# A change to a kernel

A Trainium2 kernel in Tile for eight cores. Each change is traced through the code before it is run; then its result is given, and at the end why.

## The inputs

From the reference program:

~~~python
kernel_name = 'mk_decoder_preln_d1_seqx_r8_ae37d6'
~~~

The reference program's inputs, by name, type and shape, before any split over the cores:

~~~text
x: bfloat16 [32, 64, 512]
ctx_4096: bfloat16 [32, 64, 512]
L0_attn_qkv_w: bfloat16 [12288, 512]
L0_attn_out_w: bfloat16 [512, 4096]
L0_attn_gate_w: bfloat16 [4096, 512]
L0_attn_norm_w: bfloat16 [4096]
L0_xattn_Wq: bfloat16 [64, 64]
L0_xattn_bq: bfloat16 [64]
L0_xattn_Wk: bfloat16 [64, 64]
L0_xattn_bk: bfloat16 [64]
L0_xattn_Wv: bfloat16 [64, 64]
L0_xattn_bv: bfloat16 [64]
L0_ffn_identity: bfloat16 [512, 512]
~~~

## The kernel

This version passes the check below.

~~~python
from contextlib import ExitStack
import ml_dtypes
import numpy as np
import concourse.bass as bass
import concourse.tile as tile
from concourse import mybir
BF = mybir.dt.bfloat16
F32 = mybir.dt.float32
ALU = mybir.AluOpType
ACT = mybir.ActivationFunctionType
AX = mybir.AxisListType
GROUPS = [list(range(8))]
ALL = ("core_a", "core_b", "hbm")
NJ = 4
NH = 4
def input_shard_spec():
    return {
        "L0_attn_qkv_w": (ALL, None),
        "L0_attn_gate_w": (ALL, None),
        "L0_attn_out_w": (None, ALL),
        "L0_attn_norm_w": (ALL,),
    }
def _constants():
    heads, layer, n_layers = 32, 1, 32
    base = 1.0 / 2.0 ** (8.0 / heads)
    factor = 1.0 - layer / (n_layers - 1 + 1e-5) + 1e-5
    slope = base ** (np.arange(heads) + 1.0) * factor
    p = np.arange(128)
    same = (p[:, None] // 64) == (p[None, :] // 64)
    diff = p[None, :] - p[:, None]
    keep = same & (diff >= 0)
    mask = np.where(keep[None], np.exp(-slope[:, None, None] * np.maximum(diff, 0)[None]), 0.0)
    mask = mask.reshape(8, NH, 128, 128).transpose(0, 2, 1, 3).reshape(8, 128, NH * 128)
    ident = np.eye(128)
    sel = np.zeros((128, 4, 128))
    for t in range(4):
        for c in range(16):
            sel[c::16, t, 4 * c + t] = 1.0
            sel[c::16, t, 64 + 4 * c + t] = 1.0
    twice = np.zeros((128, 128))
    twice[:64] = np.concatenate([np.eye(64), np.eye(64)], axis=1)
    common = np.concatenate([ident, sel.reshape(128, 512), twice], axis=1)
    return mask.astype(ml_dtypes.bfloat16), common.astype(ml_dtypes.bfloat16)
def kernel(tc, ins, outs):
    nc = tc.nc
    mask_np, common_np = _constants()
    mask_d = nc.inline_tensor(mask_np, name="decay_mask")
    common_d = nc.inline_tensor(common_np, name="ident_sel")
    x, ctx = ins["x"], ins["ctx_4096"]
    qkvw, gw, ow = ins["L0_attn_qkv_w"], ins["L0_attn_gate_w"], ins["L0_attn_out_w"]
    with ExitStack() as es:
        P = es.enter_context(tc.sbuf_pool(name="const", bufs=1))
        W = es.enter_context(tc.sbuf_pool(name="work", bufs=3))
        S = es.enter_context(tc.sbuf_pool(name="small", bufs=4))
        PS = es.enter_context(tc.psum_pool(name="psum", bufs=2))
        es.enter_context(nc.allow_non_contiguous_dma(reason="small parameter vectors"))
        ET = mybir.EngineType
        es.enter_context(tc.manual_schedule(engines={ET.PE, ET.Activation, ET.DVE, ET.SP}))
        common = P.tile([128, 768], BF, name="common")
        ident = common[:, 0:128]
        sel = common[:, 128:640].rearrange("p (t c) -> p t c", t=4)
        twice = common[:, 640:768]
        ctxs = P.tile([128, 4, 512], BF, name="ctxs")
        wqk = P.tile([128, 3, 128], BF, name="wqk")
        bqk = P.tile([128, 3], BF, name="bqk")
        uf = P.tile([128, 1], F32, name="uf")
        bvf = P.tile([128, 1], F32, name="bvf")
        xs = [P.tile([128, 4, 512], BF, name=f"xs{j}") for j in range(NJ)]
        xT = [P.tile([128, 4, 4, 128], BF, name=f"xT{j}") for j in range(NJ)]
        wqkT = P.tile([128, 4, 4, 256], BF, name="wqkT")
        wvT = P.tile([128, 4, 512], BF, name="wvT")
        gT = P.tile([128, 4, 512], BF, name="gT")
        oT = P.tile([128, 4, 512], BF, name="oT")
        STP = [P.tile([128, 4, 128], BF, name=f"oS{i}") for i in range(NH)]
        iT = P.tile([128, 4, 4, 128], BF, name="iT")
        idn = xs[0]
        nw = P.tile([128, 4], BF, name="nw")
        nwf = P.tile([128, 4], F32, name="nwf")
        mask = P.tile([128, 4, 128], BF, name="mask")
        xres = P.tile([128, 3, 512], BF, name="xres")
        ones = P.tile([128, 128], BF, name="ones")
        mhalf = P.tile([128, 4], F32, name="mhalf")
        epst = P.tile([128, 1], F32, name="epst")
        amat = P.tile([128, 128], BF, name="amat")
        wvp = P.tile([128, 128], BF, name="wvp")
        wvH = P.tile([128, 2, 128], BF, name="wvH")
        wvD = P.tile([128, 128], BF, name="wvD")
        PT = [P.tile([128, 4, 4, 128], BF, name=f"PT{j}") for j in range(NJ)]
        xresb = P.tile([128, 512], F32, name="xresb")
        recv01 = P.tile([128, 514], BF, name="recv01")
        recv2 = P.tile([128, 514], BF, name="recv2")
        recv3 = P.tile([128, 2056], BF, name="recv3")
        gath01 = P.tile([128, 8, 512], BF, name="gath01")
        gath2 = P.tile([64, 8, 512], BF, name="gath2")
        gath3 = [P.tile([64, 8, 256], BF, name=f"gath3{h}") for h in range(2)]
        res01 = P.tile([128, 512], BF, name="res01")
        res2 = P.tile([128, 512], BF, name="res2")
        res3 = [P.tile([128, 256], BF, name=f"res3{h}") for h in range(2)]
        part = {}
        scr = P.tile([128, 1], F32, name="scr")
        warm = P.tile([128, 512], BF, name="warm")
        xv = x.rearrange("(j t h) c f -> j (h c) t f", j=4, t=4, h=2)
        nc.sync.dma_start(out=xs[0][:, 0], in_=xv[0][:, 0])
        nc.scalar.dma_start(out=xs[0][:, 1], in_=xv[0][:, 1])
        nc.gpsimd.dma_start(out=common[:, 0:128], in_=common_d[:, 0:128])
        nc.scalar.dma_start(out=xs[0][:, 2:4], in_=xv[0][:, 2:4])
        nc.vector.memset(warm[:], 0.0)
        nc.vector.memset(wqk[:], 0.0)
        nc.vector.memset(bqk[:], 0.0)
        nc.vector.memset(mhalf[:], -0.5)
        nc.vector.memset(epst[:], 1e-5)
        nc.vector.memset(ones[:], 1.0)
        nc.vector.memset(wvD[:], 0.0)
        nc.vector.memset(wvH[:], 0.0)
        nc.vector.memset(ctxs[64:128], 0.0)
        nc.scalar.dma_start(out=wqk[0:64, 0, 0:64], in_=ins["L0_xattn_Wq"][:, :])
        nc.scalar.dma_start(out=wqk[0:64, 1, 0:64], in_=ins["L0_xattn_Wk"][:, :])
        nc.scalar.activation(out=nwf[:, 0:1], in_=mhalf[:, 0:1], func=ACT.Silu)
        def ctx_of(p):
            return ctx.rearrange("(j r) c f -> r c j f", j=4)[bass.ds(p, 1)].rearrange("o c j f -> (o c) j f")
        gpid = nc.gpsimd.partition_id()
        nc.gpsimd.dma_start(out=bqk[0:64, 0:1], in_=ins["L0_xattn_bq"].rearrange("(p o) -> p o", o=1))
        nc.gpsimd.dma_start(out=ctxs[0:64, 0:2], in_=ctx_of(gpid)[:, 0:2])
        for i in range(NH):
            nc.sync.dma_start_transpose(out=wvT[:, :, i * 128:(i + 1) * 128],
                                        in_=qkvw[i * 384 + 256:i * 384 + 384, :])
        for i in range(NH):
            nc.sync.dma_start_transpose(out=wqkT[:, :, i, :], in_=qkvw[i * 384:i * 384 + 256, :])
        pid = nc.sync.partition_id()
        nc.sync.dma_start(out=xs[1][:], in_=xv[1])
        nc.sync.dma_start(out=mask[:], in_=mask_d[bass.ds(pid, 1), :, :].rearrange("o p (i n) -> (o p) i n", i=4))
        nc.sync.dma_start(out=wqk[0:64, 2, 0:64], in_=ins["L0_xattn_Wv"][:, :])
        nc.sync.dma_start(out=bqk[0:64, 2:3], in_=ins["L0_xattn_bv"].rearrange("(p o) -> p o", o=1))
        nc.sync.dma_start(out=ctxs[0:64, 2:4], in_=ctx_of(pid)[:, 2:4])
        nc.sync.dma_start_transpose(out=gT[:], in_=gw[:, :])
        nc.sync.dma_start(out=common[:, 128:768], in_=common_d[:, 128:768])
        nc.sync.dma_start(out=xs[2][:], in_=xv[2])
        nc.sync.dma_start(out=nw[:], in_=ins["L0_attn_norm_w"].rearrange("(i p) -> p i", p=128))
        nc.sync.dma_start(out=xs[3][:], in_=xv[3])
        nc.sync.dma_start_transpose(out=oT[:], in_=ow[:, :])
        def late_loads():
            nc.sync.dma_start(out=idn[:], in_=ins["L0_ffn_identity"].rearrange("(b p) k -> p b k", p=128))
            xrv = x.rearrange("(j r) c f -> r c j f", j=4)[bass.ds(pid, 1)].rearrange("o c j f -> (o c) j f")
            nc.sync.dma_start(out=xres[64:128, 0, :], in_=xrv[:, 1])
            nc.sync.dma_start(out=xres[0:64, 0, :], in_=xrv[:, 0])
            nc.sync.dma_start(out=xres[0:64, 1:3, :], in_=xrv[:, 2:4])
            nc.sync.dma_start(out=xres[64:128, 1, :], in_=warm[64:128, :])
            nc.sync.dma_start(out=xres[64:128, 2, :], in_=xrv[:, 3])
            nc.sync.dma_start(out=recv2[64:128, 0:512], in_=warm[64:128, :])
            nc.vector.memset(recv2[64:128, 512:514], 0.0)
        def warm_up(n, tag="mm", bufs=4):
            ps = PS.tile([128, 512], F32, name="pw", tag=tag, bufs=bufs)
            for k in range(n):
                nc.tensor.matmul(ps[:], lhsT=warm[:, 0:128], rhs=warm[:], start=k == 0, stop=k == n - 1)
        def rstd_of(var_ap, n, p, eps, scale, tag):
            t = S.tile([p, n], F32, name=f"ve_{tag}", tag=f"ve_{tag}")
            nc.vector.tensor_scalar(out=t[:], in0=var_ap, scalar1=scale, scalar2=eps, op0=ALU.mult, op1=ALU.add)
            r = S.tile([p, n], F32, name=f"rs_{tag}", tag=f"rs_{tag}")
            nc.gpsimd.tensor_tensor(out=r[:], in0=t[:], in1=mhalf[0:p, 0:n], op=ALU.pow)
            return r
        def rstd_act(var_ap, scale, tag):
            sd = S.tile([128, 1], F32, name=f"sd_{tag}", tag=f"sd_{tag}")
            nc.scalar.activation(out=sd[:], in_=var_ap, func=ACT.Sqrt, scale=scale, bias=epst[:])
            r = S.tile([128, 1], F32, name=f"rc_{tag}", tag=f"rc_{tag}")
            nc.vector.reciprocal(out=r[:], in_=sd[:])
            return r
        lnr = {}
        lst = {}
        def ln_stat(j, t):
            if t == 0:
                lst[j] = S.tile([128, 4, 6], F32, name="st4", bufs=2)
            nc.vector.bn_stats(out=lst[j][:, t, :], in_=xs[j][:, t, :])
            if t == 3:
                mv = S.tile([128, 4, 2], F32, name="mv4")
                for u in range(4):
                    nc.vector.bn_aggr(out=mv[:, u, :], in_=lst[j][:, u, :])
                r = rstd_of(mv[:, :, 1], 4, 128, 1e-5, 1.0, "x4")
                for u in range(4):
                    lnr[j, u] = (mv[:, u, 0:1], r[:, u:u + 1])
        hst, hmv = {}, {}
        def ln_bn(t):
            hst[t] = S.tile([128, 6], F32, name="st", tag="st1")
            nc.vector.bn_stats(out=hst[t][:], in_=xs[0][:, t, :])
        def ln_aggr(t):
            hmv[t] = S.tile([128, 2], F32, name="mv", tag="mv1")
            nc.vector.bn_aggr(out=hmv[t][:], in_=hst[t][:])
        def ln_rstd(t):
            r = rstd_of(hmv[t][:, 1:2], 1, 128, 1e-5, 1.0, "x1")
            lnr[0, t] = (hmv[t][:, 0:1], r[:])
        def ln_apply(j, t, dst):
            m, r = lnr[j, t]
            (nc.gpsimd if j > 1 else nc.vector).tensor_scalar(out=dst, in0=xs[j][:, t, :], scalar1=m, scalar2=r, op0=ALU.subtract, op1=ALU.mult)
        xnh = {}
        def ln_norm(t):
            xnh[t] = W.tile([128, 512], BF, name="xn", bufs=4)
            ln_apply(0, t, xnh[t][:])
        def ln_head(t):
            xn = xnh[t]
            ps = PS.tile([128, 4, 128], BF, name="pxT", tag="sa", bufs=2)
            for k in range(4):
                nc.tensor.transpose(ps[:, k, :], xn[:, k * 128:(k + 1) * 128], ident)
            for sl in ((slice(0, 2), slice(2, 4)) if t < 2 else (slice(0, 4),)):
                nc.scalar.copy(out=xT[0][:, t, sl], in_=ps[:, sl])
        xn4 = {}
        def ln_rows(j, t):
            if t == 0:
                xn4[j] = W.tile([128, 4, 512], BF, name="xn4", bufs=2)
            ln_apply(j, t, xn4[j][:, t, :])
            if t == 3:
                nc.sync.dma_start_transpose(out=xT[j][:].rearrange("p t k n -> p (t k) n"),
                                            in_=xn4[j][:].rearrange("p t f -> p (t f)"))
        def xattn_setup():
            tp = PS.tile([128, 130], F32, name="tp", tag="p2", bufs=2)
            nc.tensor.matmul(tp[:, 0:128], lhsT=wqk[:, 0, :], rhs=wqk[:, 1, :], start=True, stop=True)
            nc.tensor.matmul(tp[:, 128:129], lhsT=wqk[:, 1, :], rhs=bqk[:, 0:1], start=True, stop=True)
            nc.scalar.copy(out=amat[:], in_=tp[:, 0:128])
            nc.scalar.copy(out=uf[:], in_=tp[:, 128:129])
        def xattn_setup1():
            tp = PS.tile([128, 128], F32, name="tp1", tag="p2", bufs=2)
            nc.tensor.matmul(tp[:], lhsT=wqk[:, 2, :], rhs=ident, start=True, stop=True)
            nc.vector.tensor_copy(out=wvp[:], in_=tp[:])
        def xattn_setup2():
            tp = PS.tile([128, 132], F32, name="tp2", tag="p2", bufs=2)
            nc.tensor.matmul(tp[:, 0:64], lhsT=twice, rhs=wvp[:, 0:64], start=True, stop=True)
            nc.tensor.matmul(tp[:, 64:65], lhsT=twice, rhs=bqk[:, 2:3], start=True, stop=True)
            for h in range(2):
                nc.vector.tensor_copy(out=wvD[h * 64:(h + 1) * 64, h * 64:(h + 1) * 64], in_=tp[h * 64:(h + 1) * 64, 0:64])
                nc.vector.tensor_copy(out=wvH[h * 64:(h + 1) * 64, h, 0:64], in_=tp[h * 64:(h + 1) * 64, 0:64])
            nc.vector.tensor_copy(out=bvf[:], in_=tp[:, 64:65])
        qk, prob = {}, {}
        def xattn_qk(j):
            q = W.tile([128, 512], BF, name="xq", bufs=3)
            ps = PS.tile([128, 512], F32, name="pqk", tag="p2", bufs=2)
            nc.tensor.matmul(ps[:], lhsT=amat[:], rhs=ctxs[:, j, :], start=True, stop=True)
            nc.vector.tensor_scalar(out=q[:], in0=ps[:], scalar1=uf[:], scalar2=None, op0=ALU.add)
            qk[j] = q
        def xattn_r(j, t):
            q = qk[j]
            if t == 0:
                prob[j] = (W.tile([128, 4, 512], BF, name="prob", tag="prob", bufs=2),
                           S.tile([128, 4], F32, name="psums"), S.tile([128, 4], F32, name="nmax"))
            pr, sm, nm = prob[j]
            ps = PS.tile([128, 512], F32, name="pR", tag="p2", bufs=2)
            nc.tensor.matmul(ps[:], lhsT=q[:, t * 128:(t + 1) * 128], rhs=ctxs[:, j, :], start=True, stop=True)
            nc.vector.tensor_reduce(out=nm[:, t:t + 1], in_=ps[:], axis=AX.X, op=ALU.max, negate=True)
            if t:
                xattn_scale(j, t - 1)
            nc.scalar.activation(out=pr[:, t, :], in_=ps[:], func=ACT.Exp, bias=nm[:, t:t + 1], accum_out=sm[:, t:t + 1])
        def xattn_scale(j, t):
            pr, sm, nm = prob[j]
            rc = S.tile([128, 1], F32, name="prec")
            nc.vector.reciprocal(out=rc[:], in_=sm[:, t:t + 1])
            nc.vector.tensor_scalar(out=pr[:, t, :], in0=pr[:, t, :], scalar1=rc[:], scalar2=None, op0=ALU.mult)
            if j < 3 and t == 3:
                nc.sync.dma_start_transpose(out=PT[j][:].rearrange("p t k n -> p (t k) n"),
                                            in_=pr[:].rearrange("p t f -> p (t f)"))
        def prob_transpose(j, t, copy=nc.vector.tensor_copy):
            ps = PS.tile([128, 4, 128], BF, name="pPT", tag="sa", bufs=2)
            for k in range(4):
                nc.tensor.transpose(ps[:, k, :], prob[j][0][:, t, k * 128:(k + 1) * 128], ident)
            copy(out=PT[j][:, t], in_=ps[:])
        qT, kT, gS, vS, GT, SQ, ST = {}, {}, {}, {}, {}, {}, {}
        def proj(j, lhs, func, scale, tag):
            ps = PS.tile([128, 512], F32, name="pj", tag="mm", bufs=4)
            for kk in range(4):
                nc.tensor.matmul(ps[:], lhsT=lhs[:, kk, :], rhs=xT[j][:, :, kk, :], start=kk == 0, stop=kk == 3)
            o = W.tile([128, 512], BF, name=f"o{tag}", tag=f"o{tag}", bufs=4)
            nc.scalar.activation(out=o[:], in_=ps[:], func=func, scale=scale)
            return o
        def unit_qk(j, i):
            qT[j, i] = proj(j, wqkT[:, :, i, 0:128], ACT.Silu, 1.0, "q")
            for f, a in side.get((j, f"M{i}"), ()):
                f(*a)
            kT[j, i] = proj(j, wqkT[:, :, i, 128:256], ACT.Silu, 1.0, "k")
        def unit_g(j, i):
            gS[j, i] = proj(j, gT[:, :, i * 128:(i + 1) * 128], ACT.Tanh, 0.5, "g")
        psV = {}
        def v_half(j, t, h, ks=range(4)):
            if h == 0 and 0 in ks:
                psV[j, t] = PS.tile([128, 512], F32, name="pv", tag="mm", bufs=4)
            sl = slice(h * 256, (h + 1) * 256)
            for kk in ks:
                nc.tensor.matmul(psV[j, t][:, sl], lhsT=xT[j][:, t, kk, :], rhs=wvT[:, kk, sl], start=kk == 0, stop=kk == 3)
            if h == 1:
                v_done(j, t)
        def unit_v(j, t):
            psV[j, t] = PS.tile([128, 512], F32, name="pv", tag="mm", bufs=4)
            for kk in range(4):
                nc.tensor.matmul(psV[j, t][:], lhsT=xT[j][:, t, kk, :], rhs=wvT[:, kk, :], start=kk == 0, stop=kk == 3)
            v_done(j, t)
        def v_done(j, t):
            ps = psV[j, t]
            o = W.tile([128, 512], BF, name="ov", bufs=7)
            nc.scalar.activation(out=o[:], in_=ps[:], func=ACT.Silu)
            vS[j, t] = o
        def unit_s(j, i):
            ps = PS.tile([128, 4, 128], F32, name="pS", tag="sa")
            for t in range(4):
                sl = slice(t * 128, (t + 1) * 128)
                nc.tensor.matmul(ps[:, t, :], lhsT=kT[j, i][:, sl], rhs=qT[j, i][:, sl], start=True, stop=True)
            o = STP[i]
            nc.vector.tensor_tensor(out=o[:], in0=ps[:], in1=mask[:, i:i + 1, :].to_broadcast([128, 4, 128]), op=ALU.mult)
            ST[j, i] = o
        def unit_s4(j):
            for a in (0, 2):
                ps = PS.tile([128, 2, 4, 64], F32, name="pS4", tag="sa", bufs=2)
                s4[a] = ps
                for i in (a, a + 1):
                    for t in range(4):
                        for h in range(2):
                            sl = slice(t * 128 + 64 * h, t * 128 + 64 * h + 64)
                            nc.tensor.matmul(ps[64 * h:64 * h + 64, i - a, t, :], lhsT=kT[j, i][:, sl], rhs=qT[j, i][:, sl],
                                             start=True, stop=True)
        def mask4(j, i):
            for h in range(2):
                sl = slice(64 * h, 64 * h + 64)
                nc.vector.tensor_tensor(out=STP[i][sl, :, sl], in0=s4[i // 2 * 2][sl, i % 2],
                                        in1=mask[sl, i:i + 1, sl].to_broadcast([64, 4, 64]), op=ALU.mult)
            ST[j, i] = STP[i]
        s4 = {}
        def unit_t(j, i, tag="sa"):
            ps = PS.tile([128, 512], F32, name="pA", tag=tag, bufs=2)
            for t in range(4):
                nc.tensor.matmul(ps[:, t * 128:(t + 1) * 128], lhsT=vS[j, t][:, i * 128:(i + 1) * 128],
                                 rhs=ST[j, i][:, t, :], start=True, stop=True)
            g = W.tile([128, 512], BF, name="GT", bufs=6)
            sq = W.tile([128, 512], BF, name="SQ", bufs=8)
            nc.vector.scalar_tensor_tensor(out=g[:], in0=gS[j, i][:], scalar=1.0, in1=ps[:], op0=ALU.add, op1=ALU.mult)
            nc.scalar.activation(out=sq[:], in_=ps[:], func=ACT.Square)
            GT[j, i], SQ[j, i] = g, sq
        psO = {}
        def unit_o(j, t, heads=range(NH)):
            if 0 in heads:
                psO[j, t] = PS.tile([128, 512], F32, name="pO", tag="mm", bufs=4)
            ps = psO[j, t]
            for i in heads:
                nc.tensor.matmul(ps[:], lhsT=GT[j, i][:].rearrange("p (n t) -> p t n", t=4)[:, t, :], rhs=oT[:, i, :],
                                 start=i == 0, stop=i == NH - 1)
            if NH - 1 in heads:
                dst = part[j][:, t, 0:512] if j < 3 else part[j][:, last_col(t):last_col(t) + 512]
                if j in (1, 2) or t % 2:
                    nc.scalar.copy(out=dst, in_=ps[:])
                else:
                    nc.vector.tensor_copy(out=dst, in_=ps[:])
        def unit_ohead(j, i):
            for t in range(4):
                unit_o(j, t, (i,))
        def sq_add(j, a, b):
            nc.vector.tensor_tensor(out=SQ[j, a][:], in0=SQ[j, a][:], in1=SQ[j, b][:], op=ALU.add)
        def last_col(t):
            return t * 512 + (8 if t else 0)
        def ss_dst(j):
            return part[j][:, :, 512:513] if j < 3 else part[j][:, 512:520].rearrange("p (t w) -> p t w", w=2)[:, :, 0:1]
        def unit_ss(j, heads=range(NH)):
            if j < 3:
                nc.vector.memset(part[j][:, :, 513:514], 0.0)
            ps = PS.tile([128, 4, 2], F32, name="pSS", tag="sa")
            for t in range(4):
                for i in heads:
                    nc.tensor.matmul(ps[:, t, 0:1], lhsT=SQ[j, i][:].rearrange("p (n t) -> p t n", t=4)[:, t, :], rhs=ones[:, 0:1],
                                     start=i == heads[0], stop=i == heads[-1])
            nc.vector.tensor_copy(out=ss_dst(j), in_=ps[:, :, 0:1])
        cc = [None]
        def reduce_to(j, dst):
            with tc.collective(replica_groups=GROUPS, shared_outs=[dst], shared_ins=[part[j][:]], sems=1) as c:
                inc = c.remote_dma_broadcast_einops(dst, part[j][:], remote_sem=c.sems[0],
                                                    reduce="R (S c) t f -> S (c t) f", op=ALU.add)
                c.wait_inc(c.sems[0], inc, acquire=[dst], acquire_for_writing=[part[j][:]])
        def open_last():
            cc[0] = es.enter_context(tc.collective(
                replica_groups=GROUPS, shared_outs=[t[:] for t in (recv3, gath2, *gath3)], sems=6))
        def exchange():
            c = cc[0]
            for k, lo, hi in ((0, 0, 512), (4, 512, 1032), (5, 1032, 2056)):
                sem, sl = c.sems[k], slice(lo, hi)
                inc = c.remote_dma_broadcast_einops(recv3[:, sl], part[3][:, sl], remote_sem=sem,
                                                    rearrange="R (S c) f -> S (R c) f")
                c.wait_inc(sem, inc, acquire=[recv3[:, sl]])
        def gather(c, sem, dst, src):
            inc = c.remote_dma_broadcast_einops(dst, src, remote_sem=sem, repeat="R p f -> S p R f")
            c.wait_inc(sem, inc, acquire=[dst])
        ov = outs[0].rearrange("(j r) c f -> j c r f", j=NJ)
        def store(eng, j, src, sl=slice(0, 512)):
            eng.dma_start(out=ov[j][:, :, sl], in_=src)
        class Rows:
            pass
        def stats(src, n, tag):
            st = S.tile([n, 6], F32, name=f"st_{tag}", tag=f"st_{tag}")
            mv = S.tile([n, 2], F32, name=f"mv_{tag}", tag=f"mv_{tag}")
            nc.vector.bn_stats(out=st[:], in_=src)
            nc.vector.bn_aggr(out=mv[:], in_=st[:])
            return mv, rstd_of(mv[:, 1:2], 1, n, 1e-5, 1.0, tag)
        def transposed(src, n, tag, by_dma):
            o = W.tile([128, 4, n], BF, name=tag, tag=f"{tag}{by_dma}", bufs=1)
            if by_dma:
                nc.sync.dma_start_transpose(out=o[:], in_=src[:])
                return o
            ps = PS.tile([128, 4, n], BF, name="psT", tag="p2", bufs=2)
            for t in range(4):
                nc.tensor.transpose(ps[:, t, :], src[:, t * 128:(t + 1) * 128], ident[0:n, 0:n])
            nc.scalar.copy(out=o[:], in_=ps[:])
            return o
        def p2_x1(b):
            n = b.n
            rs = rstd_of(b.recv[:, 512:513], 1, n, 1e-5, 1.0 / 4096.0, f"s{n}")
            b.x1 = W.tile([n, 512], BF, name="x1", tag=f"x1{n}", bufs=1)
            nc.vector.scalar_tensor_tensor(out=b.x1[:], in0=b.recv[:, 0:512], scalar=rs[:], in1=b.xres, op0=ALU.mult, op1=ALU.add)
        def p2_tr1(b):
            b.x1T = transposed(b.x1, b.n, "x1T", b is b01)
            b.mv1, b.r1 = stats(b.x1[:], b.n, f"y{b.n}")
        def p2_attn(b):
            ps = PS.tile([b.n, 512], F32, name="psX", tag="p2", bufs=2)
            w = 128 // len(b.js)
            for t in range(4):
                for h, j in enumerate(b.js):
                    nc.tensor.matmul(ps[h * w:(h + 1) * w, :], lhsT=b.x1T[:, t, h * w:(h + 1) * w],
                                     rhs=PT[j][:, :, t, :], start=t == 0, stop=t == 3)
            b.yn = W.tile([b.n, 512], BF, name="yn", tag=f"yn{b.n}", bufs=1)
            nc.vector.tensor_scalar(out=b.yn[:], in0=ps[:], scalar1=b.mv1[:, 0:1], scalar2=b.r1[:], op0=ALU.subtract, op1=ALU.mult)
        def p2_norm(b):
            b.mv1, b.r1 = stats(b.x1[:], b.n, "yv")
        def p2_xn(b):
            b.xn = W.tile([b.n, 512], BF, name="xnv", bufs=1)
            nc.vector.tensor_scalar(out=b.xn[:], in0=b.x1[:], scalar1=b.mv1[:, 0:1], scalar2=b.r1[:], op0=ALU.subtract, op1=ALU.mult)
        def p2_v(b):
            ps = PS.tile([128, 4, b.n], F32, name="psVT", tag="p2", bufs=2)
            for t in range(4):
                nc.tensor.matmul(ps[:, t, :], lhsT=b.xn[:, t * 128:(t + 1) * 128], rhs=wvD[:], start=True, stop=True)
            b.vT = W.tile([128, 4, b.n], BF, name="vT", bufs=1)
            nc.scalar.copy(out=b.vT[:], in_=ps[:])
        def p2_av(b):
            ps = PS.tile([b.n, 512], F32, name="psX", tag="p2", bufs=2)
            for t in range(4):
                nc.tensor.matmul(ps[:], lhsT=b.vT[:, t, :], rhs=PT[b.js[0]][:, :, t, :], start=t == 0, stop=t == 3)
            b.x2 = W.tile([b.n, 512], BF, name="x2", tag="x2v", bufs=1)
            nc.vector.scalar_tensor_tensor(out=b.x2[:], in0=ps[:], scalar=bvf[0:b.n, :], in1=b.x1[:], op0=ALU.add, op1=ALU.add)
        def p2_o(b):
            n = b.n
            ps = PS.tile([n, 512], F32, name="psV", tag="p2", bufs=2)
            nc.tensor.matmul(ps[:], lhsT=wvD[0:n, 0:n], rhs=b.yn[:], start=True, stop=True)
            b.x2 = W.tile([n, 512], BF, name="x2", tag=f"x2{n}", bufs=1)
            nc.vector.scalar_tensor_tensor(out=b.x2[:], in0=ps[:], scalar=bvf[0:n, :], in1=b.x1[:], op0=ALU.add, op1=ALU.add)
        def p2_tr2(b):
            b.x2T = transposed(b.x2, b.n, "x2T", b is b01)
            b.mv2, b.r2 = stats(b.x2[:], b.n, f"z{b.n}")
        def p2_ffn(b):
            p2_ffn_rows(b)
            p2_res(b)
        def p2_ffn_rows(b):
            b.psF = ps = PS.tile([b.n, 512], F32, name="psF", tag="p2", bufs=2)
            for t in range(4):
                nc.tensor.matmul(ps[:], lhsT=b.x2T[:, t, :], rhs=iT[:, :, t, :], start=t == 0, stop=t == 3)
        def p2_res(b):
            nc.vector.scalar_tensor_tensor(out=b.res[:], in0=b.psF[:], scalar=b.r2[:], in1=b.x2[:], op0=ALU.mult, op1=ALU.add)
        def p2_out01(b):
            with tc.collective(replica_groups=GROUPS, shared_outs=[gath01[:]], sems=1) as c:
                gather(c, c.sems[0], gath01[:], b.res[:])
            for h in range(2):
                store(nc.sync, h, gath01[h * 64:(h + 1) * 64])
        def p2_out2(b):
            gather(cc[0], cc[0].sems[1], gath2[:], b.res[0:64, :])
            store(nc.sync, 2, gath2[:])
        b01, b2 = Rows(), Rows()
        b01.n, b01.js, b01.recv, b01.xres, b01.res = 128, (0, 1), recv01, xres[:, 0, :], res01
        b2.n, b2.js, b2.recv, b2.xres, b2.res = 128, (2,), recv2, xres[:, 1, :], res2
        def tail():
            HS = (slice(0, 256), slice(256, 512))
            psS = PS.tile([128, 2], F32, name="psS", tag="mm", bufs=4)
            ps = [PS.tile([128, 256], F32, name="psY", tag="mm", bufs=4) for _ in range(2)]
            def add(t, h):
                lo = last_col(t) + h * 256
                nc.tensor.matmul(ps[h][:], lhsT=sel[:, t, :], rhs=recv3[:, lo:lo + 256], start=t == 0, stop=t == 3)
            p2_ffn_rows(b2)
            for t in range(2):
                prob_transpose(3, t, nc.scalar.copy)
            for t in range(4):
                nc.tensor.matmul(psS[:], lhsT=sel[:, t, :], rhs=recv3[:, 512 + 2 * t:514 + 2 * t], start=t == 0, stop=t == 3)
            rs = rstd_of(psS[:, 0:1], 1, 128, 1e-5, 1.0 / 4096.0, "s128")
            for t in range(2):
                for h in range(2):
                    add(t, h)
            p2_res(b2)
            p2_out2(b2)
            for h in range(2):
                for t in (2, 3):
                    add(t, h)
            x1 = W.tile([128, 512], BF, name="x1", tag="x1t", bufs=1)
            x1T = W.tile([128, 4, 128], BF, name="x1T", tag="x1Tt", bufs=1)
            wvr = W.tile([128, 2, 128], BF, name="wvr", bufs=1)
            st = S.tile([128, 2, 6], F32, name="st1t")
            mv1 = S.tile([128, 2], F32, name="mv_y128", tag="mv_y128")
            for h in range(2):
                nc.vector.scalar_tensor_tensor(out=x1[:, HS[h]], in0=ps[h][:], scalar=rs[:], in1=xresb[:, HS[h]],
                                               op0=ALU.mult, op1=ALU.add)
            prob_transpose(3, 2, nc.scalar.copy)
            for h in range(2):
                psx = PS.tile([128, 2, 128], BF, name="psT", tag="p2", bufs=2)
                for t in range(2):
                    lo = (2 * h + t) * 128
                    nc.tensor.transpose(psx[:, t, :], x1[:, lo:lo + 128], ident)
                nc.scalar.copy(out=x1T[:, 2 * h:2 * h + 2], in_=psx[:])
            for h in range(2):
                nc.vector.bn_stats(out=st[:, h, :], in_=x1[:, HS[h]])
            nc.vector.bn_aggr(out=mv1[:], in_=st[:].rearrange("p a b -> p (a b)"))
            negm = S.tile([128, 1], F32, name="negm")
            nc.vector.tensor_scalar(out=negm[:], in0=mv1[:, 0:1], scalar1=-1.0, scalar2=None, op0=ALU.mult)
            r1 = rstd_act(mv1[:, 1:2], 1.0, "y")
            nc.vector.tensor_scalar(out=wvr[:], in0=wvH[:], scalar1=r1[:], scalar2=None, op0=ALU.mult)
            psX = [PS.tile([128, 256], F32, name="psX2", tag="mm", bufs=4) for _ in range(2)]
            psT = [PS.tile([128, 2, 128], F32, name="psX2T", tag="p2", bufs=2) for _ in range(2)]
            for h in range(2):
                nc.tensor.matmul(psX[h][:], lhsT=ident, rhs=x1[:, HS[h]], start=True, stop=False, skip_group_check=True)
            psA = PS.tile([128, 256], F32, name="psX", tag="sa", bufs=2)
            for t in range(4):
                for h in range(2):
                    cs = slice(64 * h, 64 * h + 64)
                    nc.tensor.matmul(psA[cs, :], lhsT=x1T[:, t, cs], rhs=PT[3][:, 2 * h:2 * h + 2, t, :], start=t == 0, stop=t == 3)
            for t in range(4):
                nc.tensor.matmul(psT[t // 2][:, t % 2, :], lhsT=x1[:, t * 128:(t + 1) * 128], rhs=ident,
                                 start=t % 2 == 0, stop=False, skip_group_check=True)
            yn = W.tile([128, 256], BF, name="yn", tag="ynt", bufs=1)
            nc.scalar.activation(out=yn[:], in_=psA[:], func=ACT.Identity, bias=negm[:])
            x2T = W.tile([128, 4, 128], BF, name="x2T", tag="x2Tt", bufs=1)
            st2 = S.tile([128, 2, 6], F32, name="st2t")
            mv2 = S.tile([128, 2], F32, name="mv_z128", tag="mv_z128")
            for h in range(2):
                nc.tensor.matmul(psX[h][:], lhsT=wvr[:, h, :], rhs=yn[:], start=False, stop=True, skip_group_check=True)
                for t in (2 * h, 2 * h + 1):
                    nc.tensor.matmul(psT[h][:, t % 2, :], lhsT=yn[:, (t % 2) * 128:(t % 2 + 1) * 128], rhs=wvr[:, h, :],
                                     start=False, stop=t % 2 == 1, skip_group_check=True)
                nc.scalar.copy(out=x2T[:, 2 * h:2 * h + 2], in_=psT[h][:])
            for h in range(2):
                nc.vector.bn_stats(out=st2[:, h, :], in_=psX[h][:])
            nc.vector.bn_aggr(out=mv2[:], in_=st2[:].rearrange("p a b -> p (a b)"))
            x2 = W.tile([128, 512], BF, name="x2", tag="x2t", bufs=1)
            nc.scalar.copy(out=x2[:, HS[0]], in_=psX[0][:])
            r2 = rstd_act(mv2[:, 1:2], 1.0, "z")
            nc.scalar.copy(out=x2[:, HS[1]], in_=psX[1][:])
            psF = [PS.tile([128, 256], F32, name="psF", tag="sa", bufs=2) for _ in range(2)]
            for t0 in (0, 2):
                for h in range(2):
                    for t in (t0, t0 + 1):
                        nc.tensor.matmul(psF[h][:], lhsT=x2T[:, t, :], rhs=iT[:, 2 * h:2 * h + 2, t, :], start=t == 0, stop=t == 3)
            c = cc[0]
            for h in range(2):
                nc.vector.scalar_tensor_tensor(out=res3[h][:], in0=psF[h][:], scalar=r2[:], in1=x2[:, HS[h]], op0=ALU.mult, op1=ALU.add)
                gather(c, c.sems[2 + h], gath3[h][:], res3[h][0:64, :])
                store(nc.sync, 3, gath3[h][:], HS[h])
        def weights_o():
            nc.vector.tensor_scalar(out=nwf[:], in0=nw[:], scalar1=0.5, scalar2=None, op0=ALU.mult)
            for i in range(NH):
                nc.gpsimd.tensor_scalar(out=oT[:, i, :], in0=oT[:, i, :], scalar1=nwf[:, i:i + 1], scalar2=None, op0=ALU.mult)
        def ffn_centre(b):
            st = S.tile([128, 6], F32, name="stI")
            mv = S.tile([128, 2], F32, name="mvI")
            nc.vector.bn_stats(out=st[:], in_=idn[:, b, :])
            nc.vector.bn_aggr(out=mv[:], in_=st[:])
            nc.vector.tensor_scalar(out=idn[:, b, :], in0=idn[:, b, :], scalar1=mv[:, 0:1], scalar2=None, op0=ALU.subtract)
        def tail_residual():
            nc.vector.tensor_scalar(out=xresb[:], in0=xres[:, 2, :], scalar1=bvf[:], scalar2=None, op0=ALU.add)
        def ffn_weights():
            nc.sync.dma_start_transpose(out=iT[:].rearrange("p b k n -> p (b k) n"), in_=idn[:].rearrange("p b k -> p (b k)"))
        side = {}
        def beside(key, fn, *a):
            side.setdefault(key, []).append((fn, a))
        def step(key, fn, *a):
            fn(*a)
            for f, b in side.get(key, ()):
                f(*b)
        def exp_table():
            nc.scalar.activation(out=scr[:], in_=mhalf[:, 0:1], func=ACT.Exp)
        def spread(j, keys_s, keys_r):
            for t in range(4):
                beside(keys_s[t], ln_stat, j, t)
            for t in range(4):
                beside(keys_r[t], ln_rows, j, t)
        beside((0, "Q2"), xattn_setup1)
        beside((1, "V0"), late_loads)
        spread(1, [(0, "Q0")] * 2 + [(0, "Q1")] * 2, [(0, "Q2")] * 4)
        beside((0, "Q3"), xattn_setup2)
        beside((2, "V1"), xattn_qk, 2)
        beside((3, "V2"), xattn_qk, 3)
        rs = [(j, t) for j in range(4) for t in range(4)]
        slots = [(0, k) for k in ("G2", "T1", "G3")]
        slots += [(1, k) for k in ("G0", "O0", "G1", "O1", "G2")]
        slots += [(2, "G0"), (2, "G2"), (2, "G3"), (2, "T2")] + [(3, "O2"), (3, "O3"), (3, "G1"), (3, "G2")]
        beside((3, "V3"), exp_table)
        beside((3, "Q0"), prob_transpose, 3, 3)
        last = ((1, "O0"), (1, "G3"), (3, "V0"), (3, "G3"))
        for (j, t), key in zip(rs, slots):
            beside(key, xattn_r, j, t)
            if t == 3:
                beside(last[j], xattn_scale, j, 3)
        beside((0, "G2"), weights_o)
        spread(2, [(1, f"V{t}") for t in range(4)], [(1, "Q0")] * 4)
        spread(3, [(1, f"Q{t}") for t in range(4)], [(1, "Q3")] * 4)
        for b in range(4):
            beside((1, "Q0" if b < 2 else "Q1"), ffn_centre, b)
        beside((1, "Q1"), ffn_weights)
        beside((2, "V1"), unit_ss, 0, (0,))
        beside((2, "V2"), reduce_to, 0, recv01[0:64, :])
        beside((2, "O3"), reduce_to, 1, recv01[64:128, :])
        beside((3, "O3"), reduce_to, 2, recv2[0:64, :])
        for fn, key in zip((p2_x1, p2_tr1, p2_attn, p2_o, p2_tr2, p2_ffn, p2_out01),
                           ((2, "Q2"), (2, "Q3"), (3, "V1"), (3, "V3"), (3, "O1"), (3, "G1"), (3, "G1"))):
            beside(key, fn, b01)
        beside((3, "G2"), open_last)
        beside((2, "O0"), tail_residual)
        for fn, key in zip((p2_x1, p2_norm, p2_xn, p2_v, p2_av, p2_tr2),
                           ((3, "G3"), (3, "M0"), (3, "M1"), (3, "M2"), (3, "Q2"), (3, "Q3"))):
            beside(key, fn, b2)
        for j in range(3):
            beside((j, "Q3"), exp_table)
        for b in (1, 2, 3):
            beside((1, "G3"), sq_add, 0, 0, b)
        for f, t in ((ln_bn, 0), (ln_aggr, 0), (ln_rstd, 0), (ln_bn, 1), (ln_aggr, 1), (ln_norm, 0), (ln_rstd, 1),
                     (ln_bn, 2), (ln_norm, 1), (ln_aggr, 2), (ln_rstd, 2), (ln_bn, 3), (ln_aggr, 3), (ln_norm, 2),
                     (ln_rstd, 3), (ln_norm, 3)):
            f(t)
        warm_up(9)
        ln_head(0)
        xattn_setup()
        v_half(0, 0, 0, (0, 1))
        ln_head(1)
        v_half(0, 0, 0, (2, 3))
        xattn_qk(0)
        xattn_qk(1)
        v_half(0, 1, 0)
        ln_head(2)
        v_half(0, 0, 1)
        v_half(0, 1, 1)
        ln_head(3)
        step((0, "V2"), unit_v, 0, 2)
        step((0, "V3"), unit_v, 0, 3)
        for j in range(NJ):
            if j:
                for t in range(4):
                    step((j, f"V{t}"), unit_v, j, t)
                    if t == 0:
                        unit_t(j - 1, 3)
                part[j - 1] = W.tile([128, 4, 514], BF, name="part", bufs=2)
            if j > 1:
                for t in range(4):
                    if t == j:
                        unit_ss(j - 1, (0,))
                    elif t == 0:
                        for b in (1, 2, 3):
                            sq_add(j - 1, 0, b)
                    step((j, f"O{t}"), unit_o, j - 1, t)
            if j < NJ - 1:
                for i in range(NH):
                    step((j, f"Q{i}"), unit_qk, j, i)
                    if i and j not in (1,):
                        unit_s(j, i - 1)
                for i in range(NH):
                    step((j, f"G{i}"), unit_g, j, i)
                    if i == 0 and j in (1,):
                        unit_s4(j)
                        for k in range(2):
                            mask4(j, k)
                    elif i == 0:
                        unit_s(j, 3)
                    else:
                        step((j, f"T{i - 1}"), unit_t, j, i - 1)
                        if i == 1 and j in (1,):
                            for k in (2, 3):
                                mask4(j, k)
                    if j == 1:
                        step((j, f"O{i}"), unit_o, j - 1, i)
            else:
                for i in range(NH):
                    step((j, f"G{i}"), unit_g, j, i)
                for i in range(NH):
                    step((j, f"Q{i}"), unit_qk, j, i)
                    if i:
                        unit_s(j, i - 1)
                    if i > 1:
                        unit_t(j, i - 2)
        j = NJ - 1
        nc.scalar.activation(out=scr[:], in_=epst[:], func=ACT.Sqrt)
        part[j] = W.tile([128, 2056], BF, name="part", bufs=2)
        nc.vector.memset(part[j][:, 512:520], 0.0)
        unit_ohead(j, 0)
        unit_s(j, 3)
        unit_t(j, 2, "p2")
        unit_ohead(j, 1)
        sq_add(j, 0, 1)
        unit_t(j, 3)
        unit_ohead(j, 2)
        sq_add(j, 0, 2)
        unit_o(j, 0, (3,))
        unit_o(j, 1, (3,))
        unit_ss(j, (0, 3))
        unit_o(j, 2, (3,))
        unit_o(j, 3, (3,))
        exchange()
        tail()
~~~

## The check

Each version is built for the chip and then run in the instruction-level simulator with its race detector on. The run must end, and the outputs must be finite and agree with the reference within bounds. A version can fail by a data race, a semaphore race, a deadlock, NaN or inf, wrong values, a read of memory that it has not written, or a refusal by the build. The simulator fills memory that was never written with NaN and refuses most reads of bytes that still belong to an earlier tile. Tile gives a tile its slot at its first write; tiles of one tag take their slots in the order in which the code first writes them, while other ready work may be reordered; a deadlock over slots is found when the kernel is built.

## Change 1, to the kernel above

~~~diff
--- before.py
+++ after.py
@@ -632,6 +632,8 @@
         ln_head(3)
         step((0, "V2"), unit_v, 0, 2)
         step((0, "V3"), unit_v, 0, 3)
+        for i in range(NH):
+            nc.vector.memset(STP[i][:], 0.0)
         for j in range(NJ):
             if j:
                 for t in range(4):
@@ -650,11 +652,11 @@
             if j < NJ - 1:
                 for i in range(NH):
                     step((j, f"Q{i}"), unit_qk, j, i)
-                    if i and j not in (1,):
+                    if i and j not in (0,):
                         unit_s(j, i - 1)
                 for i in range(NH):
                     step((j, f"G{i}"), unit_g, j, i)
-                    if i == 0 and j in (1,):
+                    if i == 0 and j in (0,):
                         unit_s4(j)
                         for k in range(2):
                             mask4(j, k)
@@ -662,7 +664,7 @@
                         unit_s(j, 3)
                     else:
                         step((j, f"T{i - 1}"), unit_t, j, i - 1)
-                        if i == 1 and j in (1,):
+                        if i == 1 and j in (0,):
                             for k in (2, 3):
                                 mask4(j, k)
                     if j == 1:
~~~

### Trace

1. Diff, hunk by hunk.
 - Hunk 1 adds four DVE memsets of `STP[0..3]` (SBUF, `[128, 4, 128]` bf16) after the V3 step and before the `j` loop.
 - Hunk 2, first line: the Q-stage `unit_s(j, i - 1)` is now skipped at j=0 and run at j=1.
 - Hunk 2, second line: `unit_s4` and `mask4` 0, 1 move to G0 of j=0.
 - Hunk 3 moves `mask4` 2, 3 to G1 of j=0. PSUM tag `sa` (two slots) and the `oq`/`ok` tags are touched.

2. Memset. Each `STP[i]` is a distinct `const` tile, so no slot is shared or grown. A 2-byte DVE write to SBUF is legal; the narrow-write rule concerns PSUM. No earlier code reads `STP`. The neighbours on DVE are the LN and V-stage work and then j=0's side work; the memset waits on no other engine. Closed.

3. Who writes the off-diagonal blocks at j=0? `mask4` writes only `STP[i][sl, :, sl]` for sl = 0:64 and 64:128, while `unit_t` takes `rhs=ST[j, i][:, t, :]`, all 128 partitions by 128 columns. The blocks [0:64, 64:128] and [64:128, 0:64] were formerly filled by j=0's full `unit_s`. Now `nc.vector.memset(STP[i][:], 0.0)` supplies them. The mask has `keep = same & (diff >= 0)`, so zero is the right value there. Memset and `mask4` overlap on DVE in manual order and Tile tracks the WAW; `unit_t` gets RAW edges from both.

4. Schedule of `STP` by j.
 - j=0: Q1..Q3 run no `unit_s`. G0 runs `unit_s4(0)`, `mask4(0,0)`, `mask4(0,1)`. G1 runs T0, then `mask4` 2, 3. G2 runs T1, G3 runs T2.
 - j=1: V0 is followed by `unit_t(0, 3)`, reading `STP[3]`. Q1..Q3 run `unit_s(1,0..2)`, and G0 falls to `elif i == 0: unit_s(j, 3)`. All four heads are rewritten whole.
 - j=2 is the same; j=3 uses its own branch plus the final `unit_s(j, 3)`.
 Does `unit_s(1,0)` overwrite `STP[0]` before its reader? T0 of j=0 is earlier and the WAR edge is tracked. `STP[3]` is read after V0, before `unit_s(1,3)`. Is any `ST[j,i]` key missing? `mask4` sets `ST[0,0..1]` before T0 and `ST[0,2..3]` before T1. None is missing.

5. PSUM `sa` at j=0. Earlier users are four `pxT` tiles, freed by ACT copies. `unit_s4` takes both slots: A (heads 0, 1) and B (heads 2, 3), each 2·4·64·4 = 2048 bytes, one bank. T0 needs A, whose readers `mask4` 0 and 1 precede it on DVE. T0's DVE product then precedes `mask4` 2, 3; does that product depend on B being free? No: T0's matmuls use A, `vS` and `STP[0]`. T1 needs either slot: A is freed by T0's two readers, B by `mask4` 2, 3, all already issued. T2 takes whichever slot is free by then. No cycle.

6. `sa` at j=1: `unit_t(0,3)`, `unit_s(1,0)`, `(1,1)`, `(1,2)`, `(1,3)`, then T0..T2, each freed by DVE or ACT reads in code order. DVE's `unit_s(1,0)` stands behind `ffn_centre`, which waits for the `idn` DMA. That DMA needs only the old `xs[0]` readers, long past on DVE, and sits on SP at (1,V0) ahead of j=1's transposes. PE may stall there but nothing is circular.

7. `oq`/`ok`, `bufs=4`. At j=0 all four q and four k stay live until `unit_s4(0)`: exactly 4 slots each. j=1's Q0 asks for a fifth, after `unit_s4(0)` in PE order. j=1 frees them one by one. Closed. `ov` and `GT`/`SQ` lifetimes do not move.

8. Contents of `s4`. Per (i, t, h) the matmul has K=128, M=64, N=64 into partitions 64h..64h+63; all 128 partitions and all columns are written. Every one has `start=True` and stands alone, so clearing `has_written` bits in the bank loses no data, as the Trainium skill's PSUM page states. The two column tiles share a bank with full rows; the hazard there is between different row tiles, which are absent. PE writes and DVE reads of one bank are separated by dependencies.

9. `mask4` operands: output, PSUM input and mask all start at partition 0 or at 64; one PSUM input, one SBUF input. Legal. The `mask` DMA is first needed later than before, and its RAW edge remains.

10. Values: diagonal blocks hold kᵀq within each 64-row group times the same mask; indices i//2*2 and i%2 give tile 0 for heads 0, 1 and tile 2 for heads 2, 3. j=1 through `unit_s` yields masked zeros off-diagonal from finite products.

11. Forecast: no fault was found. The riskiest access is `unit_t(0, i)` reading off-diagonal `STP` blocks, closed by the added `nc.vector.memset(STP[i][:], 0.0)`. A pass is expected.

Verdict before the run: it passes the check (chance of passing: 95 in 100).

### Result

The version passed the check.

## Why change 1 passed

A near version read memory that it had not written, or went out of bounds:

~~~text
concourse.bass_interp.WorkerFailure: Worker process crashed during simulation: 1 (exit code 1), 2 (exit code 1), 3 (exit code 1), 4 (exit code 1), 5 (exit code 1), 6 (exit code 1), 7 (exit code 1), 8 (exit code 1)
Worker 1 raised RuntimeError: Attempt to read data for sbuf tensor oS0_126 (id: 24) accessed memory that's partially uninitialized
(The other workers' errors are in this exception's `raised`, and on stderr.)
~~~

From that version to this one:

~~~diff
--- before.py
+++ after.py
@@ -633,4 +633,6 @@
         step((0, "V2"), unit_v, 0, 2)
         step((0, "V3"), unit_v, 0, 3)
+        for i in range(NH):
+            nc.vector.memset(STP[i][:], 0.0)
         for j in range(NJ):
             if j:
~~~

`mask4` fills only the two diagonal blocks of each head's tile, `STP[i][sl, :, sl]`, while `unit_t` passes all 128 partitions and 128 columns, `rhs=ST[j, i][:, t, :]`. In the passing kernel the block path ran at j=1, after j=0's `unit_s` calls had written every `STP[i]` whole; the mask left zeros off the diagonal, and they stayed there.

Moving the block path to j=0 makes `mask4` the first producer. The near version shows what then happens: a read of `oS0_126`, the tile named `oS0`, that is `STP[0]`, found "partially uninitialized" memory. The message does not name the instruction; likely it is a `unit_t(0, 0)` matmul, the first reader of `STP[0]`.

The only difference is `nc.vector.memset(STP[i][:], 0.0)` for the four heads before the j loop. It writes the off-diagonal blocks, and zero is the value `keep = same & (diff >= 0)` requires. Tile orders memset, `mask4` and matmul by their overlapping accesses. At j=1 full `unit_s` rewrites the tiles, so nothing stale remains.

The rule, from the check and the message: for most reads, every byte the operand covers must have been written, even where only a zero is wanted.

The trace in hindsight. The forecast was right. Step 3 decided it: it set the two diagonal blocks that `mask4` writes against the 128 by 128 operand of `unit_t`, and named the memset as the writer of the rest.

Recounted: 2·4·64·4 = 2048 bytes per `unit_s4` tile, two `sa` slots, four live `oq` and four live `ok` tiles until `unit_s4(0)`; all agree. 

The pass settles step 6's possible stall and the slot order of steps 5 and 7: neither became a deadlock. It says nothing about chip behaviour in step 8.

To carry over. When a block-wise writer of a persistent tile is moved to an earlier iteration than the full writer, check who writes the remaining blocks before the first full-width read, and that the value written there is the one the sum needs.
